# A change to a kernel

A Trainium2 kernel in raw Bass. Each change is traced through the code before it is run; then its result is given, and at the end why.

## The inputs

From the reference program:

~~~python
kernel_name = 'mk_flamingo_gated_d2_seqx_r4_7d18ed'
~~~

The reference program's inputs, by name, type and shape:

~~~text
x: float32 [4, 512, 256]
ctx_1024: float32 [4, 1024, 256]
mask_BxSxS2_ik0: int32 [4, 512, 1024]
g_xattn: float32 [2]
g_ffn: float32 [2]
L0_ffn_ln1_g: float32 [256]
L0_ffn_ln1_b: float32 [256]
L0_ffn_Wqkv: float32 [256, 768]
L0_ffn_Wproj: float32 [256, 256]
L0_ffn_ln2_g: float32 [256]
L0_ffn_ln2_b: float32 [256]
L0_ffn_Wgate: float32 [256, 8]
L0_ffn_W1: float32 [8, 256, 1024]
L0_ffn_b1: float32 [8, 1024]
L0_ffn_W2: float32 [8, 1024, 256]
L0_ffn_b2: float32 [8, 256]
L1_xattn_Wq: float32 [256, 256]
L1_xattn_Wk: float32 [256, 256]
L1_xattn_Wv: float32 [256, 256]
L1_xattn_Wo: float32 [256, 256]
L1_ffn_w_gate: float32 [704, 256]
L1_ffn_w_up: float32 [704, 256]
L1_ffn_w_down: float32 [256, 704]
~~~

## The kernel

This version passes the check below. Parts that the changes do not touch are left out, as marked.

~~~python
import numpy as np
# ... lines 2 to 8 stand in the diff
QT = S // P
KT = SK // P
NT = B * QT
DH = D // P
NBLK, RB = 32, 33
PADI = NBLK * RB
PITCH = RB + 1
SLOTS = S + NBLK
CH = 16
NCH = SLOTS // CH
ROW = SLOTS * PITCH
# ... lines 20 to 23 left out
    return bass.AP(tensor=t.tensor, offset=t.offset + offset, ap=dims)
# ... lines 25 to 33 left out
def layer_norm(nc, es, x_sb, out_sb, name):
# ... lines 35 to 38 left out
    stats_done = es.enter_context(nc.semaphore(f"{name}_stats_done"))
    var_done = es.enter_context(nc.semaphore(f"{name}_var_done"))
    std_done = es.enter_context(nc.semaphore(f"{name}_std_done"))
    rstd_done = es.enter_context(nc.semaphore(f"{name}_rstd_done"))
    with nc.Block() as block:
        @block.vector
        def _(dve):
            for t in range(NT):
                nc.vector.bn_stats(stats[:, t, :], x_sb[:, t, :]).then_inc(stats_done, 1)
# ... lines 48 to 51 left out
            nc.vector.tensor_scalar(std[:, :], mv[:, :, 1], EPS, None, ALU.add).then_inc(var_done, 1)
# ... lines 53 to 59 left out
        def _(act):
            act.wait_ge(var_done, NT + 1)
            nc.scalar.activation(std[:, :], std[:, :], ACT.Sqrt).then_inc(std_done, 1)
def transpose_tokens(nc, es, src, dst, ident, name, scale=None, bias=None, mul=1.0):
    ps = [es.enter_context(nc.psum_tensor(f"{name}_ps{i}", [P, 512], F32)) for i in range(2)]
    turned = es.enter_context(nc.semaphore(f"{name}_turned"))
    copied = es.enter_context(nc.semaphore(f"{name}_copied"))
    groups = src.shape[1] // 4
    with nc.Block() as block:
        @block.tensor
        def _(pe):
            for n in range(groups * DH):
# ... lines 72 to 74 left out
                for q in range(4):
                    last = nc.tensor.transpose(ps[n % 2][:, q * P:(q + 1) * P],
# ... lines 77 to 90 left out
def dtw_block(nc, d, x_sb, ident, ctxT):
    dist = nc.dram_tensor("dist", [P, ROW], F32).ap()
    path = nc.dram_tensor("path", [P, ROW], BF16).ap()
    with ExitStack() as es:
        xnT = es.enter_context(nc.sbuf_tensor("xnT", [P, DH, B * S], F32))
# ... lines 96 to 102 left out
def dtw_distances(nc, d, xnT, ctxT, dist):
    with ExitStack() as es:
        sq = es.enter_context(nc.sbuf_tensor("sq", [P, 2, 2, 512], F32))
        ones2 = es.enter_context(nc.sbuf_tensor("ones2", [P, 2, 2], F32))
        add2 = es.enter_context(nc.sbuf_tensor("add2", [2, 2], F32))
        rows_i = es.enter_context(nc.sbuf_tensor("rows_i", [2, B, PADI], F32))
        rows_j = es.enter_context(nc.sbuf_tensor("rows_j", [2, B, S], F32))
        stage = es.enter_context(nc.sbuf_tensor("stage", [P, SLOTS, PITCH], F32))
        ps_n = [es.enter_context(nc.psum_tensor(f"ps_n{i}", [P, 512], F32)) for i in range(2)]
# ... lines 112 to 120 left out
        stored = es.enter_context(nc.semaphore("d_stored"))
# ... lines 122 to 133 left out
            def _(sp):
                sp.dma_start(ones2[:], d["c_ones2"]).then_inc(consts, 16)
                sp.dma_start(add2[:], d["c_add2"]).then_inc(consts, 16)
            @block.gpsimd
            def _(pool):
                nc.gpsimd.memset(rows_i[:, :, :], 1.0).then_inc(filled, 1)
                pool.wait_ge(filled, 1)
                nc.gpsimd.memset(rows_i[0:1, :, SK:PADI], FAR2).then_inc(filled, 1)
                nc.gpsimd.memset(stage[:, S:SLOTS, :], FAR).then_inc(filled, 1)
                nc.gpsimd.memset(stage[:, 0:S, 0], FAR).then_inc(filled, 1)
# ... lines 144 to 181 left out
            def _(dve):
                for k in range(RB):
                    dve.wait_ge(prod, k + 1)
                    nc.vector.tensor_scalar(stage[:, 0:S, 1 + k], ps_d[k % 2][:, :], 0.0, None,
                                            ALU.max).then_inc(clipped, 1)
            @block.scalar
            def _(act):
                for k in range(RB):
                    act.wait_ge(clipped, k + 1)
                    nc.scalar.activation(stage[:, 0:S, 1 + k], stage[:, 0:S, 1 + k], ACT.Sqrt).then_inc(rooted, 1)
            @block.sync
            def _(sp):
                sp.wait_ge(rooted, RB)
                sp.dma_start(dist.rearrange("p (s k) -> p s k", k=PITCH), stage[:, :, :]).then_inc(stored, 16)
                sp.wait_ge(stored, 16)
def dtw_path(nc, d, dist, path):
    with ExitStack() as es:
        def sb(name, shape, dt):
            return es.enter_context(nc.sbuf_tensor(name, shape, dt))
        def sem(name):
            return es.enter_context(nc.semaphore(name))
# ... lines 203 to 209 left out
        up = [sb(f"up{i}", [P, CH, RB], BF16) for i in range(2)]
# ... lines 211 to 214 left out
        ruled, coded, kept = sem("ruled"), sem("coded"), sem("kept")
# ... lines 216 to 277 left out
    def sb(name, shape, dt):
        return es.enter_context(nc.sbuf_tensor(name, shape, dt))
    def sem(name):
        return es.enter_context(nc.semaphore(name))
    on = [sb(f"on{i}", [P, CH, PITCH], BF16) for i in range(2)]
    up = [sb(f"bup{i}", [P, CH + 1, PITCH], BF16) for i in range(2)]
# ... lines 284 to 306 left out
        def _(pool):
            nc.gpsimd.memset(code_all[:, SLOTS - 1:SLOTS + 1, :], 0.0).then_inc(b_end, 1)
            nc.gpsimd.memset(up_all[:, SLOTS - 1:SLOTS + 1, :], 0.0).then_inc(b_end, 1)
# ... lines 310 to 363 left out
        def sb(name, shape, dt):
            return es.enter_context(nc.sbuf_tensor(name, shape, dt))
        def sem(name):
            return es.enter_context(nc.semaphore(name))
        onp = sb("onp", [P, S, PITCH], BF16)
        rows = sb("ctx_rows", [P, RB, D], F32)
# ... lines 370 to 372 left out
        ps = [es.enter_context(nc.psum_tensor(f"ps_e{i}", [P, 512], F32)) for i in range(4)]
        got_path, got_rows, zeroed, split = sem("got_path"), sem("got_rows"), sem("zeroed"), sem("split")
        gated, summed, added = sem("gated"), sem("summed"), sem("e_added")
# ... lines 376 to 390 left out
            def _(pool):
                nc.gpsimd.memset(rows[:, :, :], 0.0).then_inc(zeroed, 1)
            @block.scalar
            def _(act):
                act.wait_ge(gated, 16)
                nc.scalar.activation(gate[:], gate[:], ACT.Tanh).then_inc(gated, 1)
# ... lines 397 to 442 left out
        self.nc, self.es, self.stage = nc, es, stage
        self.sems = []
    def sb(self, name, shape, dt=F32):
        return self.es.enter_context(self.nc.sbuf_tensor(f"{self.stage}_{name}", shape, dt))
    def ps(self, name, shape, dt=F32):
        return self.es.enter_context(self.nc.psum_tensor(f"{self.stage}_{name}", shape, dt))
    def sem(self, name):
        s = self.es.enter_context(self.nc.semaphore(f"{self.stage}_{name}"))
        self.sems.append(s)
        return s
    def clear(self):
        for s in self.sems:
            self.nc.gpsimd.sem_clear(s)
        self.nc.all_engine_barrier()
def project_tokens(nc, nm, jobs):
    ps = [nm.ps(f"proj{i}", [P, 512]) for i in range(2)]
    done, kept = nm.sem("proj_done"), [nm.sem("proj_kept0"), nm.sem("proj_kept1")]
# ... lines 460 to 472 left out
            def _(dve):
                for n, (out, lhs, rhs, view) in enumerate(jobs):
                    if n % 2 == 0:
                        dve.wait_ge(done, n + 1)
                        nc.vector.tensor_copy(out, view(ps[n % 2])).then_inc(kept[0], 1)
# ... lines 478 to 505 left out
        def _(pool):
            for n, (src, stk, slots, scale, rest) in enumerate(jobs):
                pool.wait_ge(second, n + 1)
                a, b = slots[1]
                nc.gpsimd.tensor_copy(stk[:, :, b * HD:(b + 1) * HD], stk[:, :, a * HD:(a + 1) * HD])
        @block.scalar
        def _(act):
            for n, (src, stk, slots, scale, rest) in enumerate(jobs):
                act.wait_ge(first, n + 1)
                a = slots[0][0]
                for b in slots[0][1:]:
                    nc.scalar.copy(stk[:, :, b * HD:(b + 1) * HD], stk[:, :, a * HD:(a + 1) * HD])
def turn_stacks(nc, nm, identb, jobs):
    ps = [nm.ps(f"turn{i}", [STK, 1024], BF16) for i in range(2)]
    turned, kept = nm.sem("turn_done"), [nm.sem("turn_kept0"), nm.sem("turn_kept1")]
    units = []
# ... lines 522 to 542 left out
        def _(dve):
            copies(dve, 0, nc.vector.tensor_copy)
        @block.scalar
        def _(act):
            copies(act, 1, nc.scalar.copy)
# ... lines 548 to 555 left out
    NE = 4
# ... lines 557 to 724 left out
def project_out(nc, nm, ident, attn, w, add):
    ps = [nm.ps(f"at{i}", [P, 512]) for i in range(2)]
    py = [nm.ps(f"ay{i}", [P, 512]) for i in range(2)]
    aT = nm.sb("attnT", [P, DH, QT * P])
    turned, kept, done, added = nm.sem("at_turned"), nm.sem("at_kept"), nm.sem("at_done"), nm.sem("at_added")
    with nc.Block() as block:
        @block.tensor
        def _(pe):
            for h in range(DH):
                for t in range(QT):
                    last = nc.tensor.transpose(ps[h][:, t * P:(t + 1) * P], attn[:, t, h * P:(h + 1) * P], ident[:, :])
                last.then_inc(turned, 1)
            pe.wait_ge(kept, DH)
            for t in range(QT):
                if t >= 2:
                    pe.wait_ge(added, t - 1)
                for h in range(DH):
                    last = nc.tensor.matmul(py[t % 2][:, 0:D], aT[:, h, t * P:(t + 1) * P], w[:, h, :],
# ... lines 743 to 745 left out
        def _(act):
            for h in range(DH):
                act.wait_ge(turned, h + 1)
                nc.scalar.copy(aT[:, h, :], ps[h][:, :]).then_inc(kept, 1)
        @block.vector
        def _(dve):
            for t in range(QT):
                dve.wait_ge(done, t + 1)
                add(t, py[t % 2][:, 0:D]).then_inc(added, 1)
def self_attention(nc, d, x_sb, y_sb, ident, identb):
    with ExitStack() as es:
        hT = es.enter_context(nc.sbuf_tensor("l0_hT", [P, DH, B * S], F32))
        vecs = es.enter_context(nc.sbuf_tensor("l0_vecs", [P, 2, DH], F32))
# ... lines 759 to 763 left out
        got = es.enter_context(nc.semaphore("l0_got"))
# ... lines 765 to 777 left out
        with ExitStack() as es1:
            layer_norm(nc, es1, x_sb, y_sb, "l0a")
            hn = es1.enter_context(nc.sbuf_tensor("l0_hn", [P, NT, D], F32))
# ... lines 781 to 783 left out
        sb = Names(nc, es, "l0")
# ... lines 785 to 792 left out
            def _(dve):
                nc.vector.memset(kT[STK:STK + MAXR, :, :], 1.0)
                nc.vector.memset(vt[:, :, :, HD:HD + 1], 1.0)
                nc.vector.memset(vt[:, :, :, HD + 1:VW], 0.0)
        with nc.Fori(0, B) as b:
# ... lines 798 to 804 left out
            with ExitStack() as e1:
# ... lines 806 to 810 left out
                rotated, summed = nm.sem("rotated"), nm.sem("rsummed")
                src = qkv[:, :, :].rearrange("p t (h c e) -> p (t h) c e", h=NH, c=3)
# ... lines 813 to 828 left out
                    def _(act):
                        nc.scalar.copy(vt[:, :, :, 0:HD].rearrange("p t h e -> p (t h) e"), src[:, :, 2, :])
# ... lines 831 to 835 left out
            with ExitStack() as e1:
                nm = Names(nc, e1, "l0a")
                attend(nc, nm, ident, identb, qT, kT, vt, attn, S, True,
                       lambda qt, f: tri_q[:, 512 - (qt + 1) * P:512], lambda kt: tri_k[:, :])
                nm.clear()
            with ExitStack() as e1:
                nm = Names(nc, e1, "l0o")
                def add(t, prod):
                    y = y_sb[:, bass.ds(b * QT + t, 1), :].rearrange("p o d -> p (o d)")
                    return nc.vector.tensor_tensor(y, prod, y, ALU.add)
                project_out(nc, nm, ident, attn, wproj, add)
                nm.clear()
# ... lines 848 to 878 stand in the diff
            @block.sync
            def _(sp):
# ... lines 881 to 892 stand in the diff
                                                wg[:, h, :], start=(h == 0), stop=(h == DH - 1))
                last.then_inc(scored, 1)
                pe.wait_ge(masked, 1)
                n = NT * NEXP
                nc.tensor.matmul(pc[:, 0:n], tri[:, :], mask[:, :, :].rearrange("p t e -> p (t e)"), start=True,
# ... lines 898 to 916 stand in the diff
                nc.scalar.activation(e[:, :, :], g[:, :, :], ACT.Exp).then_inc(exped, 1)
            @block.vector
            def _(dve):
                count = [0]
                def then(i):
                    count[0] += 1
                    i.then_inc(step, 1)
                    dve.wait_ge(step, count[0])
                tt, ts = nc.vector.tensor_tensor, nc.vector.tensor_scalar
                dve.wait_ge(scored, 1)
                lg = ps[:, 0:NT * NEXP].rearrange("p (t e) -> p t e", e=NEXP)
                then(nc.vector.tensor_reduce(m[:, :], lg, AX.X, ALU.max))
                tt(g[:, :, :], lg, per_token(m), ALU.subtract).then_inc(lowered, 1)
                dve.wait_ge(exped, 1)
                then(nc.vector.tensor_reduce(s[:, :], e[:, :, :], AX.X, ALU.add))
# ... lines 932 to 948 stand in the diff
                    if t < NT - 1:
                        then(i)
# ... lines 951 to 1044 stand in the diff
        gate = nm.sb("gate", [P, 2])
        got, gated = nm.sem("got"), nm.sem("gated")
        with nc.Block() as block:
            @block.sync
            def _(sp):
                sp.dma_start(gate[:], ap_of(d[name], 0, [[0, P], [1, 2]])).then_inc(got, 16)
            @block.scalar
            def _(act):
                act.wait_ge(got, 16)
                nc.scalar.activation(gate[:], gate[:], ACT.Tanh).then_inc(gated, 1)
            @block.vector
            def _(dve):
# ... lines 1057 to 1068 stand in the diff
                def _(sp):
                    for i, n in enumerate(("L0_ffn_ln2_g", "L0_ffn_ln2_b")):
                        for h in range(DH):
                            sp.dma_start(vecs[:, i, h:h + 1],
                                         d[n][h * P:(h + 1) * P].rearrange("(p o) -> p o", o=1)).then_inc(got, 16)
                    sp.wait_ge(got, 64)
            hn = es1.enter_context(nc.sbuf_tensor("moe_hn", [P, NT, D], F32))
# ... lines 1076 to 1083 stand in the diff
        hT = es.enter_context(nc.sbuf_tensor("xa_hT", [P, DH, B * S], F32))
        w = {n: es.enter_context(nc.sbuf_tensor(f"xa_{n}", [P, DH, D], F32)) for n in ("wqT", "wkT", "wvT", "woT")}
        gate = es.enter_context(nc.sbuf_tensor("xa_gate", [P, 2], F32))
        got, gated = es.enter_context(nc.semaphore("xa_got")), es.enter_context(nc.semaphore("xa_gated"))
        with nc.Block() as block:
            @block.sync
            def _(sp):
                for n, t in w.items():
                    sp.dma_start(t[:], d[n].rearrange("(h p) n -> p h n", p=P)).then_inc(got, 16)
                sp.dma_start(gate[:], ap_of(d["g_xattn"], 0, [[0, P], [1, 2]])).then_inc(got, 16)
                sp.wait_ge(got, 80)
            @block.scalar
            def _(act):
                act.wait_ge(got, 80)
                nc.scalar.activation(gate[:], gate[:], ACT.Tanh)
# ... lines 1099 to 1102 left out
        sb = Names(nc, es, "xa")
# ... lines 1104 to 1111 left out
            def _(dve):
                nc.vector.memset(kT[STK:STK + MAXR, :, :], 1.0)
                nc.vector.memset(vt[:, :, :, HD:HD + 1], 1.0)
                nc.vector.memset(vt[:, :, :, HD + 1:VW], 0.0)
        with nc.Fori(0, B) as b:
            with ExitStack() as e0:
                mask = e0.enter_context(nc.sbuf_tensor("xa_mask", [P, QT, SK], I32))
                nm = Names(nc, e0, "xam")
                pm = [nm.ps(f"mt{i}", [P, 1024], BF16) for i in range(2)]
                mgot, biased, turned, kept = nm.sem("got"), nm.sem("biased"), nm.sem("turned"), nm.sem("kept")
                with nc.Block() as block:
                    @block.sync
                    def _(sp):
                        sp.dma_start(mask[:, :, :], d["mask_BxSxS2_ik0"][bass.ds(b, 1)].rearrange(
                            "o (t p) k -> p (o t) k", p=P)).then_inc(mgot, 16)
                    @block.vector
                    def _(dve):
                        dve.wait_ge(mgot, 16)
                        for t in range(QT):
                            nc.vector.tensor_scalar(bias_q[:, t, :], mask[:, t, :], 0.0, NEG, ALU.is_equal,
                                                    ALU.mult).then_inc(biased, 1)
                    @block.tensor
                    def _(pe):
                        pe.wait_ge(biased, QT)
                        for n in range(KT // 2):
                            if n >= 2:
                                pe.wait_ge(kept, n - 1)
                            for i in range(2):
                                for t in range(QT):
                                    kt = 2 * n + i
                                    last = nc.tensor.transpose(pm[n % 2][:, (i * QT + t) * P:(i * QT + t + 1) * P],
# ... lines 1143 to 1145 left out
                    def _(act):
                        for n in range(KT // 2):
                            act.wait_ge(turned, n + 1)
                            nc.scalar.copy(bias_k[:, 2 * n:2 * n + 2, :],
                                           pm[n % 2][:, :].rearrange("p (i s) -> p i s", i=2)).then_inc(kept, 1)
# ... lines 1151 to 1215 left out
    signed, absed, step, graded, done = nm.sem("signed"), nm.sem("absed"), nm.sem("step"), nm.sem("graded"), nm.sem("done")
# ... lines 1217 to 1226 left out
            def then(i):
                count[0] += 1
                i.then_inc(step, 1)
                dve.wait_ge(step, count[0])
# ... lines 1231 to 1288 left out
    ps = [nm.ps(f"tr{i}", [P, 512]) for i in range(4)]
    turned, kept = nm.sem("tr_turned"), [nm.sem("tr_kept0"), nm.sem("tr_kept1")]
    with nc.Block() as block:
        @block.tensor
        def _(pe):
            for n, (src, dst) in enumerate(jobs):
                r, c = src.shape
                if n >= 4:
                    pe.wait_ge(kept[n % 2], (n - 4) // 2 + 1)
                nc.tensor.transpose(ps[n % 4][0:c, 0:r], src, ident[0:r, 0:r]).then_inc(turned, 1)
# ... lines 1299 to 1305 left out
        def _(dve):
            copies(dve, 0, nc.vector.tensor_copy)
        @block.scalar
        def _(act):
            copies(act, 1, nc.scalar.copy)
def fp4_ffn(nc, d, x_sb, ident):
    with ExitStack() as es:
# ... lines 1313 to 1318 left out
            wr = nm.sb("rows", [P, 2, FPAD, D])
            wq = nm.sb("rowsq", [P, 2, FPAD, D])
            dr = nm.sb("down", [P, DH, FI])
            dq = nm.sb("downq", [P, DH, FI])
            got = nm.sem("got")
# ... lines 1324 to 1336 left out
                def _(act):
                    act.wait_ge(got, 96)
                    nc.scalar.activation(gate[:], gate[:], ACT.Tanh)
# ... lines 1340 to 1368 left out
        with nc.Fori(0, B) as b, ExitStack() as e0:
            hid = e0.enter_context(nc.sbuf_tensor("ff_hid", [P, QT, FI], F32))
            hq = e0.enter_context(nc.sbuf_tensor("ff_hq", [P, QT, FI], F32))
            with ExitStack() as e1:
# ... lines 1373 to 1380 left out
                with nc.Block() as block:
                    @block.tensor
                    def _(pe):
                        pe.wait_ge(static, 1)
                        for n, (t, f) in enumerate(units):
                            if n >= 4:
                                pe.wait_ge(mixed, n - 3)
                            for i, ps in enumerate((pg, pu)):
                                for h in range(DH):
                                    last = nc.tensor.matmul(ps[n % 4][:, 0:HALF], xb[:, h, t * P:(t + 1) * P],
# ... lines 1391 to 1414 left out
            with ExitStack() as e1:
                nm = Names(nc, e1, "ffd")
                hqT = nm.sb("hqT", [P, 2, FPAD, P])
                pt = [nm.ps(f"t{i}", [P, 1024]) for i in range(2)]
                py = [nm.ps(f"y{i}", [P, 512]) for i in range(2)]
                turned, kept, down, added = nm.sem("turned"), nm.sem("kept"), nm.sem("down"), nm.sem("added")
                last_rows = FI - (FPAD - 1) * P
                with nc.Block() as block:
                    @block.tensor
                    def _(pe):
                        def turn(t):
                            if t >= 2:
                                pe.wait_ge(kept, 2 * (t - 1))
                            for c in range(FPAD):
                                r = P if c < FPAD - 1 else last_rows
                                last = nc.tensor.transpose(pt[t % 2][0:r, c * P:(c + 1) * P], hq[:, t, c * P:c * P + r],
                                                           ident[:, :])
                            last.then_inc(turned, 1)
                        def product(t):
# ... lines 1434 to 1436 left out
                            for c in range(FPAD):
                                r = P if c < FPAD - 1 else last_rows
                                last = nc.tensor.matmul(py[t % 2][:, 0:D], hqT[0:r, t % 2, c, :], wd[0:r, c, :],
# ... lines 1440 to 1447 left out
                    def _(act):
                        for t in range(QT):
                            act.wait_ge(turned, t + 1)
                            if t >= 2:
                                act.wait_ge(down, t - 1)
                            n = FPAD - 1
                            nc.scalar.copy(hqT[:, t % 2, 0:n, :],
                                           pt[t % 2][:, 0:n * P].rearrange("p (c s) -> p c s", s=P)).then_inc(kept, 1)
                            nc.scalar.copy(hqT[0:last_rows, t % 2, n, :],
                                           pt[t % 2][0:last_rows, n * P:(n + 1) * P]).then_inc(kept, 1)
                    @block.vector
                    def _(dve):
                        for t in range(QT):
                            dve.wait_ge(down, t + 1)
                            x = x_sb[:, bass.ds(b * QT + t, 1), :].rearrange("p o d -> p (o d)")
                            nc.vector.scalar_tensor_tensor(x, py[t % 2][:, 0:D], gate[:, 1:2], x, ALU.mult,
                                                           ALU.add).then_inc(added, 1)
# ... lines 1465 to 1475 left out
def constants():
# ... lines 1477 to 1492 left out
    c["c_identb"] = bf16_bits(np.eye(P, dtype=np.float32))
    inv = 1.0 / 10000.0 ** (np.arange(0, HD, 2, dtype=np.float32) / np.float32(HD))
    ang = np.arange(S, dtype=np.float32)[:, None] * inv.astype(np.float32)
    tab = np.stack([np.sin(ang), np.cos(ang)]).astype(np.float32)
    tab = tab.reshape(2, QT, P, 1, HD // 2).transpose(2, 0, 1, 3, 4)
    c["c_rope"] = np.ascontiguousarray(np.broadcast_to(tab, (P, 2, QT, NH, HD // 2)).reshape(P, 2, QT * NH, HD // 2))
    tri = np.where(np.arange(P)[None, :] <= np.arange(P)[:, None], 0, NEG).astype(np.float32)
    c["c_tri_q"] = bf16_bits(np.concatenate([np.zeros((P, 512 - P), np.float32), tri], 1))
# ... lines 1501 to 1506 stand in the diff
    with ExitStack() as es:
        ctx_nat = es.enter_context(nc.sbuf_tensor("ctx_nat", [P, B * KT, D], F32))
        came = es.enter_context(nc.semaphore("inputs_came"))
        with nc.Block() as block:
            @block.sync
            def _(sp):
                sp.dma_start(x_sb[:], x_src.rearrange("b (t p) d -> p (b t) d", p=P)).then_inc(came, 16)
                sp.dma_start(ident[:], d["c_ident"]).then_inc(came, 16)
                sp.dma_start(identb[:], d["c_identb"].bitcast(BF16)).then_inc(came, 16)
                sp.wait_ge(came, 64)
            @block.scalar
            def _(act):
                act.dma_start(ctx_nat[:], d["ctx_1024"].rearrange("b (t p) d -> p (b t) d", p=P)).then_inc(came, 16)
            @block.gpsimd
            def _(pool):
                nc.gpsimd.memset(ctxT[:, :, :, SK:PADI], 0.0)
        transpose_tokens(nc, es, ctx_nat, lambda g, h: ctxT[:, g // 2, h, (g % 2) * 512:(g % 2) * 512 + 512],
# ... lines 1524 to 1529 stand in the diff
        ctxT = es.enter_context(nc.sbuf_tensor("ctxT", [P, B, DH, PADI], F32))
        load_all(nc, d, x_sb, ident, identb, ctxT, d["x"])
        clear_released(nc)
        if "dtw" in phases:
            dtw_block(nc, d, x_sb, ident, ctxT)
            clear_released(nc)
        if "l0" in phases:
            with ExitStack() as es1:
# ... lines 1538 to 1544 stand in the diff
            clear_released(nc)
        if "ffn" in phases:
            fp4_ffn(nc, d, x_sb, ident)
            clear_released(nc)
        stored = es.enter_context(nc.semaphore("out_stored"))
        with nc.Block() as block:
            @block.sync
            def _(sp):
                sp.dma_start(out.rearrange("b (t p) d -> p (b t) d", p=P), x_sb[:]).then_inc(stored, 16)
                sp.wait_ge(stored, 16)
# ... lines 1555 to 1570 left out
~~~

## The check

Each version is built for the chip and then run in the instruction-level simulator with its race detector on. The run must end, and the outputs must be finite and agree with the reference within bounds. A version can fail by a data race, a semaphore race, a deadlock, NaN or inf, wrong values, a read of memory that it has not written, or a refusal by the build. The simulator fills memory that was never written with NaN and refuses most reads of bytes that still belong to an earlier tile. The race detector takes semaphore waits and drains, with what follows from them, as order. Queue order serves between TensorE's matmuls and transposes, except in the row-tile case below; on another engine it does not order a compute instruction's write after an earlier compute instruction's read, whatever the distance. It also counts as data races, when nothing orders them, two engines on one PSUM bank and 32-partition quadrant, reads included; two matmuls from different row tiles of one tiling mode into one bank and quadrant; and two Pool instructions in which different Q7 cores both read or both write the same 16 partitions, the cores being counted from each operand's start partition. A wait on an engine's compute instruction covers its earlier compute instructions. Most reads of SBUF or PSUM bytes last written under another tensor's name are refused, padding included.

## Change 1, to the kernel above

~~~diff
--- before.py
+++ after.py
@@ -2,7 +2,7 @@
 import concourse.bass as bass
 from concourse import mybir
 from contextlib import ExitStack
-F32, BF16, I32, I8 = mybir.dt.float32, mybir.dt.bfloat16, mybir.dt.int32, mybir.dt.int8
+F32, BF16, I32, U32, I8 = mybir.dt.float32, mybir.dt.bfloat16, mybir.dt.int32, mybir.dt.uint32, mybir.dt.int8
 ALU, ACT, AX = mybir.AluOpType, mybir.ActivationFunctionType, mybir.AxisListType
 P = 128
 B, S, D, SK = 4, 512, 256, 1024
@@ -848,31 +848,32 @@
 NEXP, FF = 8, 4 * D
 CAP = -(-2 * B * S // NEXP)
 FC = FF // P
-def route(nc, es, d, y_sb, h2T, gatew):
+FULL = 1 << 16
+def route(nc, d, h2T, hn, xs, slots, gates, sent):
     with ExitStack() as es1:
         nm = Names(nc, es1, "rt")
         wg = nm.sb("wg", [P, DH, NEXP])
         tri = nm.sb("tri", [P, P])
         ones = nm.sb("ones", [P, P])
-        ident = nm.sb("ident", [P, P])
         rank = nm.sb("rank", [P, NT, NEXP])
-        b2 = nm.sb("b2", [NEXP, D])
+        base = nm.sb("base", [P, NT, NEXP])
+        zeros = nm.sb("zeros", [P, 8, D])
         g = nm.sb("g", [P, NT, NEXP])
         e = nm.sb("e", [P, NT, NEXP])
         eq = nm.sb("eq", [P, NT, NEXP])
-        hot = [nm.sb(f"hot{i}", [P, NT, NEXP]) for i in range(2)]
+        hot = nm.sb("hot", [P, 2, NT, NEXP])
         mask = nm.sb("mask", [P, NT, NEXP])
         before = nm.sb("before", [P, NT, NEXP])
+        val = nm.sb("val", [P, 3, NT, NEXP])
+        pick = nm.sb("pick", [P, 2, 3, NT, NEXP])
+        got_f = nm.sb("slotf", [P, 2, 2, NT])
         m = nm.sb("m", [P, NT])
         s = nm.sb("s", [P, NT])
-        gwT = nm.sb("gwT", [NEXP, NT * P])
         ps = nm.ps("lg", [P, 512])
         pc = nm.ps("cum", [P, 512])
-        pt = [nm.ps(f"gT{i}", [NEXP, 512]) for i in range(2)]
-        pb = [nm.ps(f"gb{i}", [P, 512]) for i in range(2)]
         got, scored, lowered, exped = nm.sem("got"), nm.sem("scored"), nm.sem("lowered"), nm.sem("exped")
-        step, masked, counted, weighted = nm.sem("step"), nm.sem("masked"), nm.sem("counted"), nm.sem("weighted")
-        turned, kept, biased, added = nm.sem("turned"), nm.sem("kept"), nm.sem("biased"), nm.sem("added")
+        step, masked, counted, indexed = nm.sem("step"), nm.sem("masked"), nm.sem("counted"), nm.sem("indexed")
+        zeroed, cleared = nm.sem("zeroed"), nm.sem("cleared")
         def per_token(t):
             return ap_of(t[:, :], 0, [t[:, :].ap[0], [1, NT], [0, NEXP]])
         with nc.Block() as block:
@@ -881,12 +882,26 @@
                 sp.dma_start(wg[:], d["L0_ffn_Wgate"].rearrange("(h p) n -> p h n", p=P)).then_inc(got, 16)
                 sp.dma_start(tri[:], d["c_tri"]).then_inc(got, 16)
                 sp.dma_start(ones[:], d["c_ones"]).then_inc(got, 16)
-                sp.dma_start(ident[:], d["c_ident"]).then_inc(got, 16)
                 sp.dma_start(rank[:], d["c_rank"]).then_inc(got, 16)
-                sp.dma_start(b2[:], d["L0_ffn_b2"]).then_inc(got, 16)
+                sp.dma_start(base[:], d["c_base"]).then_inc(got, 16)
+                sp.wait_ge(zeroed, 1)
+                for q in range(NEXP * CAP // (8 * P)):
+                    sp.dma_start(xs[q * 8 * P:(q + 1) * 8 * P, :].rearrange("(p r) k -> p r k", p=P),
+                                 zeros[:, :, :]).then_inc(cleared, 16)
+            @block.gpsimd
+            def _(pool):
+                nc.gpsimd.memset(zeros[:, :, :], 0.0).then_inc(zeroed, 1)
+                pool.wait_ge(cleared, 16 * (NEXP * CAP // (8 * P)))
+                pool.wait_ge(indexed, 1)
+                for t in range(NT):
+                    for c in range(2):
+                        nc.gpsimd.indirect_dma_start(
+                            xs[:, :], bass.IndirectOffsetOnAxis(slots[:, c, 0, t:t + 1], 0), hn[:, t, :], None,
+                            bounds_check=NEXP * CAP - 1, oob_is_err=False).then_inc(sent, 16)
+                pool.wait_ge(sent, 16 * 2 * NT)
             @block.tensor
             def _(pe):
-                pe.wait_ge(got, 96)
+                pe.wait_ge(got, 80)
                 for t in range(NT):
                     for h in range(DH):
                         last = nc.tensor.matmul(ps[:, t * NEXP:(t + 1) * NEXP], h2T[:, h, t * P:(t + 1) * P],
@@ -898,19 +913,6 @@
                                  stop=False)
                 nc.tensor.matmul(pc[:, 0:n], ones[:, :], before[:, :, :].rearrange("p t e -> p (t e)"), start=False,
                                  stop=True).then_inc(counted, 1)
-                pe.wait_ge(weighted, 1)
-                for q in range(NT // 4):
-                    if q >= 2:
-                        pe.wait_ge(kept, q - 1)
-                    for i in range(4):
-                        last = nc.tensor.transpose(pt[q % 2][:, i * P:(i + 1) * P], gatew[:, 4 * q + i, :], ident[:, :])
-                    last.then_inc(turned, 1)
-                for t in range(NT):
-                    pe.wait_ge(kept, t // 4 + 1)
-                    if t >= 2:
-                        pe.wait_ge(added, t - 1)
-                    nc.tensor.matmul(pb[t % 2][:, 0:D], gwT[:, t * P:(t + 1) * P], b2[:, :], start=True,
-                                     stop=True).then_inc(biased, 1)
             @block.scalar
             def _(act):
                 act.wait_ge(lowered, 1)
@@ -932,17 +934,17 @@
                 then(nc.vector.reciprocal(s[:, :], s[:, :]))
                 then(tt(g[:, :, :], e[:, :, :], per_token(s), ALU.mult))
                 then(nc.vector.tensor_copy(e[:, :, :], g[:, :, :]))
-                dve.wait_ge(got, 96)
+                dve.wait_ge(got, 80)
                 for i in range(2):
                     then(nc.vector.tensor_reduce(m[:, :], e[:, :, :], AX.X, ALU.max))
                     then(tt(eq[:, :, :], e[:, :, :], per_token(m), ALU.is_equal))
                     then(tt(eq[:, :, :], eq[:, :, :], rank[:, :, :], ALU.mult))
                     then(nc.vector.tensor_reduce(m[:, :], eq[:, :, :], AX.X, ALU.max))
-                    then(tt(hot[i][:, :, :], eq[:, :, :], per_token(m), ALU.is_equal))
+                    then(tt(hot[:, i, :, :], eq[:, :, :], per_token(m), ALU.is_equal))
                     if i == 0:
-                        then(nc.vector.scalar_tensor_tensor(e[:, :, :], hot[0][:, :, :], -2.0, e[:, :, :], ALU.mult,
+                        then(nc.vector.scalar_tensor_tensor(e[:, :, :], hot[:, 0, :, :], -2.0, e[:, :, :], ALU.mult,
                                                             ALU.add))
-                then(tt(mask[:, :, :], hot[0][:, :, :], hot[1][:, :, :], ALU.add))
+                then(tt(mask[:, :, :], hot[:, 0, :, :], hot[:, 1, :, :], ALU.add))
                 then(nc.vector.memset(before[:, 0, :], 0.0))
                 for t in range(1, NT):
                     i = tt(before[:, t, :], before[:, t - 1, :], mask[:, t - 1, :], ALU.add)
@@ -951,94 +953,181 @@
                 i.then_inc(masked, 1)
                 dve.wait_ge(counted, 1)
                 cum = pc[:, 0:NT * NEXP].rearrange("p (t e) -> p t e", e=NEXP)
-                then(ts(eq[:, :, :], cum, float(CAP), None, ALU.is_le))
-                then(tt(mask[:, :, :], mask[:, :, :], eq[:, :, :], ALU.mult))
-                tt(gatew[:, :, :], g[:, :, :], mask[:, :, :], ALU.mult).then_inc(weighted, 1)
-                for q in range(NT // 4):
-                    dve.wait_ge(turned, q + 1)
-                    nc.vector.tensor_copy(gwT[:, q * 512:(q + 1) * 512], pt[q % 2][:, :]).then_inc(kept, 1)
-                for t in range(NT):
-                    dve.wait_ge(biased, t + 1)
-                    tt(y_sb[:, t, :], pb[t % 2][:, 0:D], y_sb[:, t, :], ALU.add).then_inc(added, 1)
-def experts(nc, d, y_sb, h2T, gatew):
+                ts(val[:, 0, :, :], cum, float(CAP), float(FULL), ALU.is_gt, ALU.mult)
+                ts(val[:, 1, :, :], cum, float(CAP), None, ALU.min)
+                then(ts(val[:, 2, :, :], cum, float(CAP), None, ALU.is_le))
+                then(tt(val[:, 0, :, :], val[:, 0, :, :], cum, ALU.add))
+                tt(val[:, 2, :, :], val[:, 2, :, :], g[:, :, :], ALU.mult)
+                tt(val[:, 0, :, :], val[:, 0, :, :], base[:, :, :], ALU.add)
+                then(tt(val[:, 1, :, :], val[:, 1, :, :], base[:, :, :], ALU.add))
+                for c in range(2):
+                    for v in range(3):
+                        i = tt(pick[:, c, v, :, :], val[:, v, :, :], hot[:, c, :, :], ALU.mult)
+                then(i)
+                for c in range(2):
+                    for v in range(2):
+                        i = nc.vector.tensor_reduce(got_f[:, c, v, :], pick[:, c, v, :, :], AX.X, ALU.add)
+                    nc.vector.tensor_reduce(gates[:, c, :], pick[:, c, 2, :, :], AX.X, ALU.add)
+                then(i)
+                nc.vector.tensor_copy(slots[:, :, :, :], got_f[:, :, :, :]).then_inc(indexed, 1)
+        nm.clear()
+def experts(nc, d, y_sb, ident, vecs, xs, ys, slots, gates, came):
+    NE = 4
+    ST = CAP // P
     with ExitStack() as es:
         nm = Names(nc, es, "ex")
-        w1 = [nm.sb(f"w1_{i}", [P, DH, FF]) for i in range(2)]
-        w2 = [nm.sb(f"w2_{i}", [P, FC, D]) for i in range(2)]
-        b1 = [nm.sb(f"b1_{i}", [P, FC]) for i in range(2)]
-        hm = [nm.sb(f"hm{i}", [P, FC, 512]) for i in range(2)]
-        pu = [nm.ps(f"up{i}", [P, 512]) for i in range(4)]
+        w1 = [nm.sb(f"w1_{i}", [P, DH, FF]) for i in range(NE)]
+        w2 = [nm.sb(f"w2_{i}", [P, FC, D]) for i in range(NE)]
+        b1 = [nm.sb(f"b1_{i}", [P, FC]) for i in range(NE)]
+        b2 = [nm.sb(f"b2_{i}", [P, D]) for i in range(NE)]
+        xr = [nm.sb(f"xr{i}", [P, ST, D]) for i in range(2)]
+        xT = [nm.sb(f"xT{i}", [P, DH, CAP]) for i in range(2)]
+        hm = [nm.sb(f"hm{i}", [P, FC, CAP]) for i in range(2)]
+        yr = nm.sb("yr", [P, 2, ST, D])
+        pt = [nm.ps(f"t{i}", [P, CAP]) for i in range(2)]
+        pu = [nm.ps(f"up{i}", [P, CAP]) for i in range(4)]
         pd = [nm.ps(f"dn{i}", [P, 512]) for i in range(2)]
-        got = [nm.sem("got0"), nm.sem("got1")]
-        up, act_done, down, added = nm.sem("up"), nm.sem("act"), nm.sem("down"), nm.sem("added")
-        units = [(i, tb) for i in range(2) for tb in range(B)]
-        with nc.Fori(0, NEXP // 2) as pair:
+        got = [nm.sem(f"got{i}") for i in range(NE)]
+        rows = [nm.sem(f"rows{i}") for i in range(2)]
+        turned, kept = nm.sem("turned"), nm.sem("kept")
+        up, gelued, down, summed = nm.sem("up"), nm.sem("gelued"), nm.sem("down"), nm.sem("summed")
+        stored = [nm.sem(f"stored{i}") for i in range(2)]
+        with nc.Fori(0, NEXP // NE) as turn:
             with nc.Block() as block:
                 @block.sync
                 def _(sp):
-                    for i in range(2):
-                        ex = pair * 2 + i
+                    def load_rows(i):
+                        if i >= 2:
+                            sp.wait_ge(turned, DH * (i - 1))
+                        sp.dma_start(xr[i % 2][:, :, :], xs[bass.ds((turn * NE + i) * CAP, CAP), :].rearrange(
+                            "(t p) k -> p t k", p=P)).then_inc(rows[i % 2], 16)
+                    load_rows(0)
+                    for i in range(NE):
+                        ex = turn * NE + i
                         sp.dma_start(w1[i][:, :, :], d["L0_ffn_W1"][bass.ds(ex, 1)].rearrange(
                             "o (h p) n -> p (o h) n", p=P)).then_inc(got[i], 16)
                         sp.dma_start(b1[i][:, :], d["b1_epc"][bass.ds(ex, 1)].rearrange(
-                            "o p c -> p (o c)")).then_inc(got[i], 16)
-                        sp.dma_start(w2[i][:, :, :], d["L0_ffn_W2"][bass.ds(ex, 1)].rearrange(
+                            "o p c -> p (o c)", p=P)).then_inc(got[i], 16)
+                        if i == 0:
+                            load_rows(1)
+                    for i in range(2, NE):
+                        load_rows(i)
+                    for i in range(NE):
+                        sp.wait_ge(summed, (i + 1) * ST)
+                        sp.dma_start(ys[bass.ds((turn * NE + i) * CAP, CAP), :].rearrange("(t p) k -> p t k", p=P),
+                                       yr[:, i % 2, :, :]).then_inc(stored[i % 2], 16)
+                    for i in range(2):
+                        sp.wait_ge(stored[i], 16 * NE // 2)
+                @block.scalar
+                def _(act):
+                    for i in range(NE):
+                        ex = turn * NE + i
+                        act.dma_start(w2[i][:, :, :], d["L0_ffn_W2"][bass.ds(ex, 1)].rearrange(
                             "o (c p) n -> p (o c) n", p=P)).then_inc(got[i], 16)
+                        src = d["L0_ffn_b2"][bass.ds(ex, 1), :].rearrange("o n -> (o n)").partition_broadcast(P)
+                        act.dma_start(b2[i][:, :], src).then_inc(got[i], 16)
+                    for i in range(NE):
+                        act.wait_ge(got[i], 64)
+                        if i >= 2:
+                            act.wait_ge(down, (i - 1) * ST)
+                        for c in range(FC):
+                            k = i * FC + c
+                            act.wait_ge(up, k + 1)
+                            nc.scalar.activation(hm[i % 2][:, c, :], pu[k % 4][:, :], ACT.Gelu,
+                                                 bias=b1[i][:, c:c + 1]).then_inc(gelued, 1)
                 @block.tensor
                 def _(pe):
-                    def ups(n):
-                        i, tb = units[n]
-                        if tb == 0:
-                            pe.wait_ge(got[i], 48)
+                    def turns(i):
+                        pe.wait_ge(rows[i % 2], 16 * (i // 2 + 1))
+                        for h in range(DH):
+                            if i >= 1:
+                                pe.wait_ge(kept, DH * (i - 1) + h + 1)
+                            for t in range(ST):
+                                last = nc.tensor.transpose(pt[h][:, t * P:(t + 1) * P],
+                                                           xr[i % 2][:, t, h * P:(h + 1) * P], ident[:, :])
+                            last.then_inc(turned, 1)
+                    def ups(i):
+                        pe.wait_ge(kept, DH * (i + 1))
+                        pe.wait_ge(got[i], 64)
                         for c in range(FC):
-                            k = n * FC + c
+                            k = i * FC + c
                             if k >= 4:
-                                pe.wait_ge(act_done, k - 3)
+                                pe.wait_ge(gelued, k - 3)
                             for h in range(DH):
                                 last = nc.tensor.matmul(pu[k % 4][:, :], w1[i][:, h, c * P:(c + 1) * P],
-                                                        h2T[:, h, tb * 512:(tb + 1) * 512], start=(h == 0),
-                                                        stop=(h == DH - 1))
+                                                        xT[i % 2][:, h, :], start=(h == 0), stop=(h == DH - 1))
                             last.then_inc(up, 1)
-                    def downs(n):
-                        i, tb = units[n]
-                        pe.wait_ge(act_done, (n + 1) * FC)
-                        for q in range(4):
-                            k = n * 4 + q
+                    def downs(i):
+                        pe.wait_ge(gelued, (i + 1) * FC)
+                        for t in range(ST):
+                            k = i * ST + t
                             if k >= 2:
-                                pe.wait_ge(added, k - 1)
+                                pe.wait_ge(summed, k - 1)
                             for c in range(FC):
-                                last = nc.tensor.matmul(pd[k % 2][:, 0:D], hm[n % 2][:, c, q * P:(q + 1) * P],
+                                last = nc.tensor.matmul(pd[k % 2][:, 0:D], hm[i % 2][:, c, t * P:(t + 1) * P],
                                                         w2[i][:, c, :], start=(c == 0), stop=(c == FC - 1))
                             last.then_inc(down, 1)
-                    ups(0)
-                    for n in range(1, len(units)):
-                        ups(n)
-                        downs(n - 1)
-                    downs(len(units) - 1)
-                @block.scalar
-                def _(act):
-                    for n, (i, tb) in enumerate(units):
-                        if tb == 0:
-                            act.wait_ge(got[i], 48)
-                        if n >= 2:
-                            act.wait_ge(down, (n - 1) * 4)
-                        for c in range(FC):
-                            k = n * FC + c
-                            act.wait_ge(up, k + 1)
-                            nc.scalar.activation(hm[n % 2][:, c, :], pu[k % 4][:, :], ACT.Gelu,
-                                                 bias=b1[i][:, c:c + 1]).then_inc(act_done, 1)
+                    turns(0)
+                    for i in range(NE):
+                        ups(i)
+                        if i + 1 < NE:
+                            turns(i + 1)
+                        if i:
+                            downs(i - 1)
+                    downs(NE - 1)
                 @block.vector
                 def _(dve):
-                    for n, (i, tb) in enumerate(units):
-                        for q in range(4):
-                            k, t = n * 4 + q, tb * 4 + q
+                    def keep(i):
+                        for h in range(DH):
+                            dve.wait_ge(turned, DH * i + h + 1)
+                            if i >= 2:
+                                dve.wait_ge(up, (i - 1) * FC)
+                            nc.vector.tensor_scalar(xT[i % 2][:, h, :], pt[h][:, :], vecs[:, 0, h:h + 1],
+                                                    vecs[:, 1, h:h + 1], ALU.mult, ALU.add).then_inc(kept, 1)
+                    def sums(i):
+                        for t in range(ST):
+                            k = i * ST + t
                             dve.wait_ge(down, k + 1)
-                            if n >= 4:
-                                dve.wait_ge(added, k - 15)
-                            gs = gatew[:, t, bass.ds(pair * 2 + i, 1)]
-                            nc.vector.scalar_tensor_tensor(y_sb[:, t, :], pd[k % 2][:, 0:D], gs, y_sb[:, t, :],
-                                                           ALU.mult, ALU.add).then_inc(added, 1)
+                            if i >= 2 and t == 0:
+                                dve.wait_ge(stored[i % 2], 16 * (i // 2))
+                            nc.vector.tensor_tensor(yr[:, i % 2, t, :], pd[k % 2][:, 0:D], b2[i][:, :],
+                                                    ALU.add).then_inc(summed, 1)
+                    dve.wait_ge(got[0], 64)
+                    keep(0)
+                    for i in range(NE):
+                        if i + 1 < NE:
+                            keep(i + 1)
+                        if i:
+                            sums(i - 1)
+                    for j in range(1, NE):
+                        dve.wait_ge(got[j], 64)
+                    sums(NE - 1)
             nm.clear()
+    with ExitStack() as es:
+        nm = Names(nc, es, "gb")
+        NR = len(came)
+        back = nm.sb("back", [P, NR, D])
+        added = nm.sem("added")
+        units = [(t, c) for c in range(2) for t in range(NT)]
+        with nc.Block() as block:
+            @block.gpsimd
+            def _(pool):
+                for n, (t, c) in enumerate(units):
+                    if n >= NR:
+                        pool.wait_ge(added, n - NR + 1)
+                    nc.gpsimd.indirect_dma_start(back[:, n % NR, :], None, ys[:, :],
+                                                 bass.IndirectOffsetOnAxis(slots[:, c, 1, t:t + 1], 0),
+                                                 bounds_check=NEXP * CAP - 1,
+                                                 oob_is_err=False).then_inc(came[n % NR], 16)
+            @block.vector
+            def _(dve):
+                for n, (t, c) in enumerate(units):
+                    dve.wait_ge(came[n % NR], 16 * (n // NR + 1))
+                    if n >= NT:
+                        dve.wait_ge(added, n - NT + 1)
+                    nc.vector.scalar_tensor_tensor(y_sb[:, t, :], back[:, n % NR, :], gates[:, c, t:t + 1],
+                                                   y_sb[:, t, :], ALU.mult, ALU.add).then_inc(added, 1)
+        nm.clear()
 def gated_add(nc, d, name, layer, x_sb, y_sb):
     with ExitStack() as es:
         nm = Names(nc, es, f"ga_{name}{layer}")
@@ -1057,12 +1146,15 @@
                 dve.wait_ge(gated, 1)
                 nc.vector.scalar_tensor_tensor(x_sb[:, :, :], y_sb[:, :, :], gate[:, layer:layer + 1], x_sb[:, :, :],
                                                ALU.mult, ALU.add)
-def moe(nc, d, x_sb, y_sb, ident):
+def moe(nc, d, x_sb, y_sb, ident, sent, came):
+    xs = nc.dram_tensor("expert_in", [NEXP * CAP, D], F32).ap()
+    ys = nc.dram_tensor("expert_out", [NEXP * CAP, D], F32).ap()
     with ExitStack() as es:
-        h2T = es.enter_context(nc.sbuf_tensor("moe_hT", [P, DH, B * S], F32))
-        gatew = es.enter_context(nc.sbuf_tensor("moe_gate", [P, NT, NEXP], F32))
+        slots = es.enter_context(nc.sbuf_tensor("moe_slots", [P, 2, 2, NT], U32))
+        gates = es.enter_context(nc.sbuf_tensor("moe_gates", [P, 2, NT], F32))
+        vecs = es.enter_context(nc.sbuf_tensor("moe_vecs", [P, 2, DH], F32))
         with ExitStack() as es1:
-            vecs = es1.enter_context(nc.sbuf_tensor("moe_vecs", [P, 2, DH], F32))
+            h2T = es1.enter_context(nc.sbuf_tensor("moe_hT", [P, DH, B * S], F32))
             got = es1.enter_context(nc.semaphore("moe_got"))
             with nc.Block() as block:
                 @block.sync
@@ -1076,8 +1168,8 @@
             layer_norm(nc, es1, y_sb, hn, "lnm")
             transpose_tokens(nc, es1, hn, lambda g, h: h2T[:, h, g * 512:(g + 1) * 512], ident, "mT",
                              scale=vecs[:, 0, :], bias=vecs[:, 1, :])
-        route(nc, es, d, y_sb, h2T, gatew)
-        experts(nc, d, y_sb, h2T, gatew)
+            route(nc, d, h2T, hn, xs, slots, gates, sent)
+        experts(nc, d, y_sb, ident, vecs, xs, ys, slots, gates, came)
     gated_add(nc, d, "g_ffn", 0, x_sb, y_sb)
 def cross_attention(nc, d, x_sb, ident, identb, ctxT):
     with ExitStack() as es:
@@ -1501,6 +1593,7 @@
     c["c_tri_k"] = bf16_bits(tri.T)
     c["c_tri"] = np.ascontiguousarray(np.tri(P, dtype=np.float32).T)
     c["c_ones"] = np.ones((P, P), np.float32)
+    c["c_base"] = np.ascontiguousarray(np.broadcast_to(np.arange(NEXP, dtype=np.float32) * CAP - 1, (P, NT, NEXP)))
     c["c_rank"] = np.ascontiguousarray(np.broadcast_to(np.arange(NEXP, 0, -1, dtype=np.float32), (P, NT, NEXP)))
     return c
 def load_all(nc, d, x_sb, ident, identb, ctxT, x_src):
@@ -1524,6 +1617,8 @@
                          ident, "cT")
 def build(nc, d, out, phases=("dtw", "l0", "xa", "ffn")):
     with ExitStack() as es:
+        sent = es.enter_context(nc.semaphore("rows_sent"))
+        came = [es.enter_context(nc.semaphore(f"rows_came{i}")) for i in range(8)]
         x_sb = es.enter_context(nc.sbuf_tensor("x_sb", [P, NT, D], F32))
         ident = es.enter_context(nc.sbuf_tensor("ident", [P, P], F32))
         identb = es.enter_context(nc.sbuf_tensor("identb", [P, P], BF16))
@@ -1538,7 +1633,7 @@
                 y_sb = es1.enter_context(nc.sbuf_tensor("y_sb", [P, NT, D], F32))
                 self_attention(nc, d, x_sb, y_sb, ident, identb)
                 clear_released(nc)
-                moe(nc, d, x_sb, y_sb, ident)
+                moe(nc, d, x_sb, y_sb, ident, sent, came)
                 clear_released(nc)
         if "xa" in phases:
             cross_attention(nc, d, x_sb, ident, identb, ctxT)
~~~

### Trace

1. Hunks in order.
 - Header: adds `U32`.
 - `route`: gains `base`, `zeros`, `val`, `pick`, `got_f` and a joint `hot`; loses the `b2` bias product, its PSUM tiles and its semaphores.
 - SP block: 5 loads on `got`, then 4 clearing stores to `xs`.
 - Pool block: memset and 32 scatters on `sent`.
 - PE and DVE blocks: transposes and bias go, slot arithmetic comes.
 - `experts`: now 4 experts per turn, over gathered rows, storing `ys`; then a gather stage with `back`, `came`, `added`.
 - `moe`: DRAM `xs`/`ys`; `h2T` is scoped to `es1`, `vecs` outlives it.
 - `constants` gets `c_base`; `build` allocates `sent` and 8 `came`.

2. Counts: NT = 4*4 = 16, CAP = 2*4*512/8 = 512, FC = 8, ST = 4, NE = 4, so 2 turns. `NEXP * CAP // (8 * P)` = 4096/1024 = 4 clears. `got`: wg, tri, ones, rank, base give 5*16 = 80, matching both `wait_ge(got, 80)`.

3. Removed waits: `weighted`, `turned`, `kept`, `biased` and `added` leave with the only instructions that used them in `route`. Does anything still read `gatew`? Its readers, the transposes and the old expert sums, are gone. Closed.

4. Scatter order. Pool memsets `zeros` and raises `zeroed`; SP waits 1, stores 4 disjoint 1024-row pieces; Pool waits `cleared` 64 and `indexed` 1. Every row of `xs` therefore has zeros before a scatter. Pool ends on `sent` 16*32 = 512. The Trainium skill warns about semaphores shared by DMAs in flight, but the only wait here is for the full total, so no partial count can satisfy it.

5. Can two scatters write one row? `val[0]` = cum + 65536*(cum > 512) + e*512 - 1. `c_tri` is the transpose of lower-triangular ones, so the count is inclusive: first token gives cum 1 and slot e*512; the 512th gives e*512+511. A dropped token gets at least 65536+512, beyond `bounds_check` 4095. Kept (token, expert) pairs have distinct counts, and both choices enter `mask`. Rows are unique inside a DMA and across all 32. Whether the detector takes actual rows or the whole `xs` is not shown; the actual addresses do not meet.

6. DVE arithmetic. `val[0]`, `val[1]`, `val[2]` are written, with `then` on the third, which covers the earlier two. `then(tt(val[:, 0...], cum))` waits before `base` is added. The next `then` sits on `val[1]`, last of three. The six `pick` products end in `then(i)`. Reductions: `i` is the last `got_f` reduce, while the c = 1 `gates` reduce follows it. Does anyone read those gates unordered? The slots copy follows that reduce and raises `indexed`; the next gate reader is in the last gather block, after Pool's wait, block ends and `clear()`. Closed. Operand legality: `cum` is the sole PSUM input each time; all starts are partition 0. Integers near 70000 are exact in fp32, and the cast to `U32` sees nonnegative integers.

7. `vecs` now outlives `es1`, and SP waits `got` 64 before leaving its block. `hn` is scattered inside `es1`, unscaled; `keep` applies scale and bias through `vecs[:, 0, h:h+1]` and `vecs[:, 1, h:h+1]`, both fp32, after the transpose puts features on partitions. Empty rows become the bias, finite.

8. PSUM in `experts`: `pt` 2, `pu` 4, `pd` 2, total 8 banks. SBUF: w1 32768, w2 32768, b1 128, b2 4096, xr 8192, xT 8192, hm 32768, yr 8192 = 127104; persistent x, y, ctxT, idents about 67344. Near 190 KiB of about 208. Fits.

9. PE order: turns0, ups0, turns1, ups1, turns2, downs0, ups2, turns3, downs1, ups3, downs2, downs3. DVE: keep0, keep1, keep2, sums0, keep3, sums1, sums2, sums3.
 - First: `load_rows(0)` gives rows[0] 16; turns0 gives turned 2; keep0 gives kept 2; ups0 passes with `got[0]` 64 (w1, b1, w2, b2).
 - Middle: `load_rows(2)` waits turned 2, so xr[0] is free; turns2 waits rows[0] 32 and kept 3, 4; keep2 waits up 8, when ups0 has read xT[0]. downs0 then needs gelued 8 and summed 1, 2, supplied by sums0 after keep2.
 - ups2 needs ACT for expert 2, which waits down 4: downs0 is earlier on PE. Expert 3 waits down 8: downs1 precedes ups3.
 - keep3 waits turned 7, 8 and up 16; turns3 precedes downs1 on PE. No cycle.
 - Last: sums3 follows down 16, and SP stores at summed 16.

10. Does sums1 read `b2[1]` before DVE waits `got[1]`? That DVE wait comes later, but sums1 waits `down` 5, and PE reached downs1 only after `wait_ge(got[1], 64)` in ups1. Order follows transitively.

11. `yr`: sums2 at t = 0 waits `stored[0]` 16, the store of expert 0. The second store on that parity waits summed 12, hence follows it. SP leaves at 32 on both. `pu[k % 4]` waits gelued k-3, `pd` waits summed k-1. `rows` and `stored` each have one DMA in flight per parity. The loop's `clear()` meets finished increments only.

12. Layout: `"(t p) k -> p t k"` puts row t*128+p at xr[p, t]; xT column t*128+p matches; `pd` and `ys` use the same map.

13. Gather: n = 0..31, slot n % 8. Pool waits added n-7 before reusing `back`, so `came[j]` has one DMA in flight; DVE waits 16*(n//8+1), at last 64. At n = 16, DVE waits added 1, the earlier update of y_sb[:, 0]. Indices use min(cum, 512), at most 4095, and `ys` is fully stored over 8 experts. A dropped pair has gate 0 on a finite row. Bias inside the gated product equals the old gate-times-`b2` sum.

14. No fault was met. The riskiest access is the set of 32 unordered scatters into `xs`; `val[0]` with the bounds check keeps rows distinct, and `wait_ge(sent, 16 * 2 * NT)` closes them before any load. Remaining doubt concerns the detector's view of indirect destinations and unseen builder limits. A pass is forecast.

Verdict before the run: it passes the check (chance of passing: 77 in 100).

### Result

The version passed the check.

## Why change 1 passed

A near version failed with a semaphore race:

~~~text
SemaphoreRace: Pool (I-6415) drains, which waits for semaphore $218 ex_stored0 to reach 64, the software DGE's count for the DMAs it queued on it, but the semaphore is at 32 after being decremented or cleared without a dma_reset: on hardware Pool is still waiting (dma_reset the semaphore before clearing it).
~~~

From that version to this one (the hunks that bear on the fault; 5 others are left out):

~~~diff
--- before.py
+++ after.py
@@ -874,5 +874,5 @@
         got, scored, lowered, exped = nm.sem("got"), nm.sem("scored"), nm.sem("lowered"), nm.sem("exped")
         step, masked, counted, indexed = nm.sem("step"), nm.sem("masked"), nm.sem("counted"), nm.sem("indexed")
-        zeroed, cleared, sent = nm.sem("zeroed"), nm.sem("cleared"), nm.sem("sent")
+        zeroed, cleared = nm.sem("zeroed"), nm.sem("cleared")
         def per_token(t):
             return ap_of(t[:, :], 0, [t[:, :].ap[0], [1, NT], [0, NEXP]])
@@ -1013,4 +1013,10 @@
                     for i in range(2, NE):
                         load_rows(i)
+                    for i in range(NE):
+                        sp.wait_ge(summed, (i + 1) * ST)
+                        sp.dma_start(ys[bass.ds((turn * NE + i) * CAP, CAP), :].rearrange("(t p) k -> p t k", p=P),
+                                       yr[:, i % 2, :, :]).then_inc(stored[i % 2], 16)
+                    for i in range(2):
+                        sp.wait_ge(stored[i], 16 * NE // 2)
                 @block.scalar
                 def _(act):
@@ -1030,12 +1036,4 @@
                             nc.scalar.activation(hm[i % 2][:, c, :], pu[k % 4][:, :], ACT.Gelu,
                                                  bias=b1[i][:, c:c + 1]).then_inc(gelued, 1)
-                @block.gpsimd
-                def _(pool):
-                    for i in range(NE):
-                        pool.wait_ge(summed, (i + 1) * ST)
-                        pool.dma_start(ys[bass.ds((turn * NE + i) * CAP, CAP), :].rearrange("(t p) k -> p t k", p=P),
-                                       yr[:, i % 2, :, :]).then_inc(stored[i % 2], 16)
-                    for i in range(2):
-                        pool.wait_ge(stored[i], 16 * NE // 2)
                 @block.tensor
                 def _(pe):
@@ -1108,7 +1106,6 @@
     with ExitStack() as es:
         nm = Names(nc, es, "gb")
-        NR = 8
+        NR = len(came)
         back = nm.sb("back", [P, NR, D])
-        came = [nm.sem(f"came{i}") for i in range(NR)]
         added = nm.sem("added")
         units = [(t, c) for c in range(2) for t in range(NT)]
@@ -1621,4 +1618,6 @@
 def build(nc, d, out, phases=("dtw", "l0", "xa", "ffn")):
     with ExitStack() as es:
+        sent = es.enter_context(nc.semaphore("rows_sent"))
+        came = [es.enter_context(nc.semaphore(f"rows_came{i}")) for i in range(8)]
         x_sb = es.enter_context(nc.sbuf_tensor("x_sb", [P, NT, D], F32))
         ident = es.enter_context(nc.sbuf_tensor("ident", [P, P], F32))
~~~

The easiest place to break was the clearing of semaphores on which Pool had queued DMAs. The rule comes from the message: a Pool drain waits for the software DGE's running count, and `nm.clear()` lowers the semaphore with no `dma_reset`.

In the near version Pool stored `ys` on `stored`, made by `nm.sem`. Each turn puts two stores on each parity, 2*16 = 32. After two turns the DGE counts 64, but the `nm.clear()` at the end of turn one took the first 32 away, so the semaphore is at 32, as the message states for `ex_stored0`.

Here `sp.dma_start(ys[...` issues those stores from SP, so the per-turn clear touches no software-DGE count. The indirect DMAs stay on Pool, and `sent` and `came` are now allocated in `build` with `es.enter_context(nc.semaphore(...))`. They are absent from `self.sems` and outlive the stage; their final counts, 512 and 64 each, stand. In the near version both were `nm.sem` semaphores and were cleared too; whether they alone would have failed was not run. The body of `clear_released` is left out; it was called after `moe` while `build` still held both.

On a chip. No chip run of this version is shown, and a pass in the simulator leaves that open.

The trace in hindsight. Step 11 decided the loop's waits: SP leaves at 32 on both `stored` semaphores before `clear()`. It says "The loop's `clear()` meets finished increments only", which is true, but finished increments were not enough in the near version, whose Pool also waited for 32. The trace never asked which engine queued the DMAs being cleared, nor why `sent` and `came` are allocated in `build`.

The result settles the doubt in step 14 about indirect destinations, for these inputs, and the builder limits. The space estimate in step 8 did not have to decide.

To carry over. When a change issues DMAs from Pool, check whether their semaphores are cleared, above all inside a loop: where a later Pool drain still waits for the software DGE's running count, as in the message, the clear needs a `dma_reset` before it even when every increment has arrived.
